# A change to a kernel

A Trainium2 kernel in raw Bass. Each change is traced through the code before it is run; then its result is given, and at the end why.

## The inputs

The reference program's inputs, by name, type and shape:

~~~text
x: float32 [128, 32, 128]
ctx_1024: float32 [128, 257, 128]
mask_BxSxS2_ik1: int32 [128, 32, 257]
L0_xattn_Wq: float32 [128, 128]
L0_xattn_bq: float32 [128]
L0_xattn_Wk: float32 [128, 128]
L0_xattn_bk: float32 [128]
L0_xattn_Wv: float32 [128, 128]
L0_xattn_bv: float32 [128]
L0_xattn_Wo: float32 [128, 128]
L0_xattn_bo: float32 [128]
L0_attn_w_q: float32 [128, 128]
L0_attn_w_k: float32 [128, 32]
L0_attn_w_v: float32 [128, 32]
L0_attn_w_o: float32 [128, 128]
L0_ffn_Wg: float32 [128, 8]
L0_ffn_W1: float32 [8, 128, 256]
L0_ffn_W2: float32 [8, 256, 128]
~~~

## The kernel

This version passes the check below. Parts that the changes do not touch are left out, as marked.

~~~python
from contextlib import ExitStack
import numpy as np
import concourse.bass as bass
from concourse import mybir
F32 = mybir.dt.float32
I32 = mybir.dt.int32
F32R = mybir.dt.float32r
BF16 = mybir.dt.bfloat16
ALU = mybir.AluOpType
ACT = mybir.ActivationFunctionType
AX_X = mybir.AxisListType.X
P = 128
# ... lines 13 to 16 left out
BIG = float(2.0 ** 100)
EPS = 1e-5
DENSE = 16
SORTED = 16
SLOTS = (SORTED * P + 8 * (P - 1)) // P
ROW = 2 * P + 2
NOWHERE = 1 << 16
def shape_constants(B, S):
    c = np.arange(P)
    one = np.float32
    out = {}
    out["ident"] = np.eye(P, dtype=one)
    out["headmask"] = (((c % 32) // HD)[:, None] == np.arange(4)[None, :]).astype(one)
    f = (c % HD) % 4
    inv = (1.0 / np.float32(10000.0) ** (np.arange(4, dtype=one) * 2.0 / HD)).astype(one)
    ang = (np.arange(S, dtype=one)[None, :] * inv[f][:, None]).astype(one)
    sign = np.where(c % HD < 4, -1.0, 1.0).astype(one)[:, None]
    out["rope"] = np.concatenate([np.cos(ang), np.sin(ang) * sign], axis=1).astype(one)
    e, t = c % 8, c // 8
    same = e[:, None] == e[None, :]
    out["same_expert"] = same.astype(one)
    out["earlier_tile"] = (same & (t[:, None] < t[None, :])).astype(one)
    head = c // HD
    out["head16"] = (head[:, None] == np.arange(16)[None, :]).astype(one)
    out["same_query"] = (c[:, None] % SQ == c[None, :] % SQ).astype(one)
    i, k = np.arange(SORTED), np.arange(SLOTS)
    reset = np.broadcast_to((np.arange(8 * SORTED) % SORTED != 0), (P, 8 * SORTED))
# ... lines 44 to 50 stand in the diff
_CONSTS = ["ident", "headmask", "rope", "same_expert", "earlier_tile", "rank", "head16", "same_query", "sorting"]
def perceiver_block(nc, x, ctx_in, mask, Wq, bq, Wk, bk, Wv, bv, Wo, bo,
                    w_q, w_k, w_v, w_o, Wg, W1, W2,
                    c_ident, c_head, c_rope, c_same, c_earlier, c_rank, c_head16, c_query, c_sort, out):
    NB, S, D = x.shape
    S2 = ctx_in.shape[1]
    T = NB * S
    NT = T // P
    KC = (S2 - 1) // P
    E, F = Wg.shape[1], W1.shape[2]
    FC = F // P
    CAP = max(1, T // E)
    assert (D, S, NB % BT, S2 - KC * P, E) == (P, SQ, 0, 1, 8)
    SCALE = 1.0 / float(np.sqrt(np.float32(HD)))
    HALVES = NT // 16
    NP = NB // 2
    KEYS = KC * P
    LATE = DENSE // 4
    assert NT == DENSE + SORTED and E * SORTED == P
    with ExitStack() as ctx:
        def sb(name, shape, dt=F32):
            return ctx.enter_context(nc.sbuf_tensor(name, shape, dt))
# ... lines 73 to 77 left out
        psum = [banks01[0][:, :], banks01[1][:, :]] + [EB[:, k, :] for k in range(NG)] \
# ... lines 79 to 82 left out
        same = sb("same", [P, P])
# ... lines 84 to 102 left out
        wqk = sb("wqk", [P, 4, P])
        wg_s = sb("wg_s", [P, E])
        X = sb("X", [P, NT, P])
        QT = sb("QT", [P, T])
        OT = sb("OT", [P, T])
        stats = sb("stats", [P, NT, 6])
        mv = sb("mv", [P, NT, 2])
        std = sb("std", [P, NT])
        rstd = sb("rstd", [P, NT])
        shift = sb("shift", [P, NT])
        STAT = sb("STAT", [P, NT, BT, 2, NG])
        ML = sb("ML", [P, NT], I32)
        MLB = sb("MLB", [P, NT])
        VL = sb("VL", [P, P])
        xn = sb("xn", [P, 2, 4, P])
        xg = sb("xg", [P, 2, 512])
        XV = sb("XV", [P, 4, 2, P])
        xt = XV[:, :, 0, :]
        KB = sb("KB", [P, 4, BT, NG, SQ])
# ... lines 122 to 133 stand in the diff
        KLT = sbc("KLT", [P, NB])
        KLB = sbc("KLB", [P, NB, 16])
        DIFF = sbc("DIFF", [P, 2, 4, NT, NG])
        MIN = sbc("MIN", [P, 4, NT, NG])
        TOTAL = sbc("TOTAL", [P, 4, NT, NG])
        COEF = sbc("COEF", [P, 2, NT, 4 * NG])
        VLT = sbc("VLT", [P, NT, P])
        OC = sbc("OC", [P, 2, BT * P])
        CX = sbc("CX", [P, 4, 2, KEYS // 32, 32])
        MK = sbc("MK", [P, 4, 2, KEYS], I32)
        MZ = sbc("MZ", [P, 4, 2, KEYS], BF16)
        CT = sbc("CT", [P, 2, 2 * KEYS])
        KS = sbc("KS", [P, 2, 2 * KEYS])
        VT = sbc("VT", [P, 4, 2 * KEYS])
        QB = sbc("QB", [P, 2, BT, 4, SQ])
        PR = sbc("PR", [P, BT, NG, KEYS])
        PT = sbc("PT", [P, 2, 2, NG, KEYS])
        cross.close()
        W1H = sb("W1H", [P, E, F], F32R)
# ... lines 153 to 155 left out
        PAY = sb("PAY", [P, SORTED, ROW])
        QKR = sb("QKR", [P, 4, 2, P])
# ... lines 158 to 167 left out
        XSL = sb("XSL", [P, SLOTS - SORTED, ROW])
        GROUPS = [0, 1, 4, 8, 12, 16, SLOTS]
        def row(t):
            return PAY[:, t, :] if t < SORTED else XSL[:, t - SORTED, :]
# ... lines 172 to 180 left out
        HST = xg[:, :, :].rearrange("p a c -> p (a c)")[:, 0:3 * F].rearrange("p (t f) -> p t f", t=3)
        CNT, CUM, FULL = (xt[:, k, :].rearrange("p (e i) -> p e i", e=E) for k in range(3))
        TILES = sb("TILES", [P, 3, E])
        SLOTF = sb("SLOTF", [P, SORTED])
        SLOT = sb("SLOT", [P, SORTED], I32)
        PAST = sb("PAST", [1, SLOTS, E])
        OWNF = sb("OWNF", [1, SLOTS])
        OWN = sb("OWN", [1, SLOTS], I32)
        SPREAD = TQ
        RTO = xg
        OTP = SX
        ELAST = DIFF[:, 1, :, :, :]
        CLAST = xt[:, 0, :]
        CLT = xt[:, 1, :]
        v_last = nc.dram_tensor("v_last", (NB, P), F32, kind="Internal").ap()
        rows_in = nc.dram_tensor("rows_in", (SLOTS * P, ROW), F32, kind="Internal").ap()
        assert NB == P
        PRB = sb("PRB", [P, NT, E])
        rmx = sb("rmx", [P, NT])
# ... lines 200 to 208 stand in the diff
        KEY = sb("KEY", [P, NT, E])
        RT = sb("RT", [P, NT, E])
        any_ = sb("any_", [P, NT])
        GATE = sb("GATE", [P, NT, E])
        HT = [[TQ[:, FC * k + j, :, :].rearrange("p w c -> p (w c)") for j in range(FC)] for k in range(2)]
        KEPT = [[OT[:, e * 512:(e + 1) * 512] for e in range(E)],
                [(KB if e < 4 else QD)[:, e % 4, :, :, :].rearrange("p b h q -> p (b h q)") for e in range(E)],
                [(SX if e < 4 else SP)[:, e % 4, :, :].rearrange("p b k -> p (b k)") for e in range(E)],
                [QT[:, e * 512:(e + 1) * 512] for e in range(E)]]
        NLX = 4
        ld_x = [sem(f"ld_x{j}") for j in range(NLX)]
        ld_q = sem("ld_q")
        ld_wx = sem("ld_wx")
        ld_s = sem("ld_s")
        ld_ffn = sem("ld_ffn")
        dve_c = sem("dve_c")
        n0_std = sem("n0_std")
        n0_rstd = sem("n0_rstd")
        n0_xn = sem("n0_xn")
# ... lines 228 to 327 left out
        t_pe = sem("t_pe")
        t_dve = sem("t_dve")
# ... lines 330 to 332 left out
        f_y = sem("f_y")
        f_keep = sem("f_keep")
        f_late = sem("f_late")
        fill_ok = sem("fill_ok")
        filled = sem("filled")
        pay_x = sem("pay_x")
        s_gate = sem("s_gate")
        s_slot = sem("s_slot")
        s_own = sem("s_own")
        sent = sem("sent")
        ld_w = sem("ld_w")
        ld_row = [sem(f"ld_row{k}") for k in range(len(GROUPS) - 1)]
        s_t = sem("s_t")
        s_xt = sem("s_xt")
        s_h = sem("s_h")
        s_g = sem("s_g")
        s_y = sem("s_y")
        s_f = sem("s_f")
        st_row = sem("st_row")
        st_out = sem("st_out")
# ... lines 353 to 359 stand in the diff
        def pair(i, r):
            return 4 * i + r, r % 4, 2 * i + r // 2
        def step_range(eng, step):
            for p in range(8):
                step(p // 4, p % 4)
            with eng.Fori(2, NP // 4 - 1) as i:
                for r in range(4):
                    step(i, r)
            for p in range(NP - 4, NP):
                step(p // 4, p % 4)
        def static(t):
            return isinstance(t, int)
        def pipeline(eng, stages, n, width, lags):
            def step(t, j):
                for lag, body in stages:
                    if not isinstance(t, int) or 0 <= t - lag < n:
                        body(t - lag, (j - lag) % width)
            fill = width * ((lags + width - 1) // width + 1)
            for t in range(fill):
# ... lines 379 to 385 left out
        def mm(o, l, r, start=True, stop=True):
            return nc.tensor.matmul(o, l, r, start=start, stop=stop, skip_group_check=True)
# ... lines 388 to 391 left out
        small_s = [(sw_q, w_q), (sw_k, w_k), (sw_v, w_v), (same, c_same), (earlier, c_earlier),
                   (rank, c_rank), (wg_s, Wg), (sort_c, c_sort)]
# ... lines 394 to 397 left out
        def _(sp):
# ... lines 399 to 403 left out
            def load_pair(p, k, first):
# ... lines 405 to 414 left out
                for e in range(2):
                    sp.dma_start(MK[:, k, e, :], mask[bass.ds(2 * p + e, 1), :, 0:KEYS]
                                 .broadcast_to([4, SQ, KEYS])).then_inc(ld_mask[k], 16)
# ... lines 418 to 428 left out
            for b in range(BT):
                sp.dma_start(VLT[b * SQ:(b + 1) * SQ, :, :],
                             v_last.rearrange("(i b a) c -> b a i c", b=BT, a=1)[b].broadcast_to([SQ, NT, P]))\
                    .then_inc(ld_vl, 16)
            sp.wait_ge(fill_ok, 2)
            sp.dma_start(rows_in.rearrange("(k p) c -> p k c", p=P),
                         fill[:, :].rearrange("p (a c) -> p a c", a=1).broadcast_to([P, SLOTS, ROW]))\
# ... lines 436 to 445 left out
            own = [sp.value_load(OWN[0:1, t:t + 1], min_val=0, max_val=E - 1) for t in range(SLOTS)]
            sp.wait_ge(f_late, 4 * (E + E // 2))
            for t in range(SLOTS):
                sp.dma_start(expert_w1(t), W1[bass.ds(own[t], 1), :, :].rearrange("a c f -> c (a f)")).then_inc(ld_w, 16)
            sp.wait_ge(sent, 16 * SORTED)
            for k, (a, z) in enumerate(zip(GROUPS, GROUPS[1:])):
                dst = PAY[:, a:z, :] if a < SORTED else XSL[:, a - SORTED:z - SORTED, :]
# ... lines 453 to 457 left out
            sp.wait_ge(st_row, 16 * SLOTS)
        @block.scalar
        def _(act):
# ... lines 461 to 463 left out
            for j, bvec in enumerate((bq, bk, bv)):
# ... lines 465 to 500 left out
            def exponents(i, r, g):
                p, k, t = pair(i, r)
                act.wait_ge(dve_min, 4 * p + (g + 1))
                for e in range(2):
                    b = 2 * (k % 2) + e
                    nc.scalar.activation(PR[:, b, g, :], EB[:, g, e * KEYS:(e + 1) * KEYS], ACT.Exp,
                                         bias=STAT[:, bass.ds(t, 1), b, 1, g:g + 1].rearrange("p a g -> p (a g)"),
                                         scale=-1.0,
                                         accum_out=STAT[:, bass.ds(t, 1), b, 0, g:g + 1]
# ... lines 510 to 528 left out
            def spread(u, j):
# ... lines 530 to 532 left out
                nc.scalar.activation(SPREAD[:, j, :, :].rearrange("p i (h d) -> p (i h) d", d=HD),
                                     COEF[:, 0, 4 * u:4 * u + 4, :].rearrange("p i (h a) -> p (i h) a", a=1)
                                     .broadcast_to([P, 64, HD]), ACT.Copy).then_inc(act_spread, 1)
# ... lines 536 to 580 left out
            def own_keys(t, j):
                act.wait_ge(a_qk, t + 1)
                wait_reuse(act, a_s, t - 3)
                for g in range(NG):
                    rows = slice(g * 32, g * 32 + 32)
                    last = nc.scalar.activation(KB[rows, j, :, g, :],
                                                QKR[rows, j, 1, :].rearrange("p (b k) -> p b k", b=BT), ACT.Copy)
# ... lines 588 to 607 left out
            def gelu(i, e):
                u = i * E + e
                for j in range(FC):
                    act.wait_ge(f_h, u * FC + (j + 1))
                    if j == 0 and not (isinstance(u, int) and u < 2):
                        act.wait_ge(f_y, u - 1)
                    nc.scalar.activation(HT[e % 2][j], psum[2 * (e % 2) + j][:, :], ACT.Gelu)\
                        .then_inc(f_g, 1)
            def keep(i, e):
                act.wait_ge(f_y, i * E + e + 1)
# ... lines 618 to 631 left out
            for t in range(SLOTS + 1):
                if t < SLOTS:
# ... lines 634 to 637 left out
        def _(pool):
# ... lines 639 to 642 left out
            nc.gpsimd.memset(fill[:, ROW - 1:ROW].bitcast(I32), NOWHERE).then_inc(fill_ok, 1)
# ... lines 644 to 647 left out
            nc.gpsimd.tensor_scalar(SEL_Q[:, :], query[:, :], BIG, None, ALU.mult).then_inc(sel_ok, 1)
            def queries_by_head(t, k, first):
                if not first:
                    pool.wait_ge(pe_s, 2 * t - 2)
                nc.gpsimd.tensor_tensor(
                    QB[:, k, :, :, :],
                    QT[:, bass.ds(t * P, P)].rearrange("p (b a q) -> p b a q", b=BT, a=1).broadcast_to([P, BT, 4, SQ]),
                    headmask[:, :].rearrange("p (a h c) -> p a h c", a=1, c=1).broadcast_to([P, BT, 4, SQ]),
                    ALU.mult).then_inc(pool_q, 1)
            def masked_keys(k):
                nc.gpsimd.tensor_scalar(MZ[:, k, :, :], MK[:, k, :, :], 0.0, None, ALU.is_equal).then_inc(pool_m, 1)
            def keep_own(t, k):
                pool.wait_ge(ev_o, 2 * t + 2)
                own = OC[:, k, :].rearrange("p (b h q) -> p b h q", b=BT, h=4)
                nc.gpsimd.tensor_tensor(
                    own, own, headmask[:, :].rearrange("p (a h c) -> p a h c", a=1, c=1).broadcast_to([P, BT, 4, SQ]),
                    ALU.mult).then_inc(pool_c, 1)
                pool.wait_ge(pool_c, 2 * t + 1)
                nc.gpsimd.tensor_tensor(own[:, :, 0:2], own[:, :, 0:2], own[:, :, 2:4], ALU.add).then_inc(pool_c, 1)
                pool.wait_ge(pool_c, 2 * t + 2)
                nc.gpsimd.tensor_tensor(OT[:, bass.ds(t * P, P)].rearrange("p (b q) -> p b q", b=BT),
                                        own[:, :, 0], own[:, :, 1], ALU.add).then_inc(pool_o, 1)
# ... lines 670 to 681 left out
            nc.gpsimd.tensor_tensor(X[:, :, :], X[:, :, :],
                                    BROW[:, :].rearrange("p (a c) -> p a c", a=1).broadcast_to([P, NT, P]),
                                    ALU.add).then_inc(x_biased, 1)
# ... lines 685 to 687 left out
            nc.gpsimd.tensor_tensor(
                KLB[:, :, :], KLT[:, :].rearrange("p (n a) -> p n a", a=1).broadcast_to([P, NB, 16]),
                head16[:, :].rearrange("p (a h) -> p a h", a=1).broadcast_to([P, NB, 16]), ALU.mult)\
                .then_inc(klb_ok, 1)
            pool.wait_ge(ld_ml, 16)
            nc.gpsimd.tensor_scalar(MLB[:, :], ML[:, :], 0.0, BIG, ALU.is_equal, ALU.mult).then_inc(mlb_ok, 1)
# ... lines 694 to 698 left out
            def coefficients(c):
                cs = slice(8 * c, 8 * c + 8)
                pool.wait_ge(m_inv, c + 1)
                for w in range(2):
                    nc.gpsimd.tensor_tensor(COEF[:, w, cs, :].rearrange("p i (g k) -> p k i g", g=NG),
                                            DIFF[:, w, :, cs, :], TOTAL[:, :, cs, :], ALU.mult).then_inc(m_coef, 1)
            def last_values(u, j):
# ... lines 706 to 708 left out
                nc.gpsimd.tensor_tensor(SPREAD[:, 2 + j, :, :].rearrange("p i (h d) -> p (i h) d", d=HD),
                                        VLT[:, 4 * u:4 * u + 4, :].rearrange("p i (h d) -> p (i h) d", d=HD),
                                        COEF[:, 1, 4 * u:4 * u + 4, :].rearrange("p i (h a) -> p (i h) a", a=1)
                                        .broadcast_to([P, 64, HD]), ALU.mult).then_inc(pool_clv, 1)
            def weigh_out(u, j):
                pool.wait_ge(act_r, u + 1)
                wait_reuse(pool, dve_otn, u - 1)
                nc.gpsimd.tensor_tensor(OTP[:, j, :, :].rearrange("p n k -> p (n k)"), OT[:, u * 512:(u + 1) * 512],
                                        RTO[:, j, :], ALU.mult).then_inc(pool_t1, 1)
# ... lines 718 to 728 left out
            def rotate(t, j):
                pool.wait_ge(a_tq, 2 * t + 2)
                wait_reuse(pool, a_s, t - 3)
                nc.gpsimd.tensor_tensor(QKR[:, j, :, :], TQ[:, j, 0::2, :], TQ[:, j, 1::2, :], ALU.add)\
                    .then_inc(a_qk, 1)
            def spread_queries(t, j):
                pool.wait_ge(a_qk, t + 1)
                nc.gpsimd.tensor_tensor(
                    QD[:, j, :, :, :],
                    QKR[:, j, 0, :].rearrange("p (b a q) -> p b a q", b=BT, a=1).broadcast_to([P, BT, 4, SQ]),
                    headmask[:, :].rearrange("p (a h c) -> p a h c", a=1, c=1).broadcast_to([P, BT, 4, SQ]),
                    ALU.mult).then_inc(a_qd, 1)
            def normalise_probs(t, j):
                pool.wait_ge(a_inv, t + 1)
                nc.gpsimd.tensor_tensor(
                    SX[:, j, :, :], SX[:, j, :, :],
                    sinv[:, j, :].rearrange("p (n a) -> p n a", a=1).broadcast_to([P, 16, SQ]),
                    ALU.mult).then_inc(a_pn, 1)
# ... lines 747 to 756 left out
            nc.gpsimd.tensor_copy(PAY[:, :, ROW - 1].bitcast(I32), token_s).then_inc(pay_x, 1)
# ... lines 758 to 762 left out
            for i in range(SORTED):
                nc.gpsimd.indirect_dma_start(rows_in[:, :], bass.IndirectOffsetOnAxis(SLOT[:, i:i + 1], 0),
                                             PAY[:, i, :], None).then_inc(sent, 16)
            for t in range(SLOTS):
                pool.wait_ge(ld_row[group_of(t)], 16)
                pool.wait_ge(s_f, t + 1)
                nc.gpsimd.indirect_dma_start(
                    out.rearrange("b s d -> (b s) d"),
                    bass.IndirectOffsetOnAxis(row(t)[:, ROW - 1:ROW].bitcast(I32), 0),
                    row_out(t), None, bounds_check=T - 1, oob_is_err=False).then_inc(st_row, 16)
        @block.tensor
        def _(pe):
# ... lines 775 to 777 left out
            mm(psum[4][0:1, 0:P], bias[:, 2:3], wo_s[:, :]).then_inc(brow_pe, 1)
            pe.wait_ge(ones_ok, 1)
            pe.wait_ge(brow_ok, 1)
            mm(psum[5][:, 0:P], ones1[0:1, :], brow[0:1, :]).then_inc(brow_all, 1)
# ... lines 782 to 787 left out
            def queries(u, h):
                pe.wait_ge(n0_xt, u + 1)
                wait_reuse(pe, n0_qt, u - 1)
                mm(psum[2 + h][:, :], wq_s[:, :], xg[:, h, :]).then_inc(n0_q, 1)
            pipeline(pe, [(0, turn_norm), (1, queries)], NT // 4, 2, 2)
            def keys(i, r):
# ... lines 794 to 796 left out
                mm(psum[0], wk_s[:, :], CT[:, k % 2, :]).then_inc(pe_k, 1)
            def values(i, r):
# ... lines 799 to 803 left out
                for c in range(2 * KC):
                    last = mm(psum[6][:, c * P:(c + 1) * P], CT[:, k % 2, c * P:(c + 1) * P], wv_s[:, :])
                last.then_inc(pe_v, 1)
            def energies(i, r):
# ... lines 808 to 810 left out
                for g in range(NG):
                    rows = slice(32 * g, 32 * g + 32)
                    mm(EB[:, g, :], SEL_Q[rows, :], MZ[rows, k, :, :].rearrange("p e k -> p (e k)"), stop=False)
# ... lines 814 to 816 left out
                for e in range(2):
                    for g in range(NG):
                        rows = slice(32 * g, 32 * g + 32)
                        cols = slice(e * KEYS, (e + 1) * KEYS)
                        last = mm(EB[:, g, cols],
# ... lines 822 to 835 left out
            def attend(i, r):
# ... lines 837 to 840 left out
                for e in range(2):
                    b = 2 * (k % 2) + e
                    for j in range(KC):
                        for g in range(NG):
                            c = (e * KC + j) * P + 32 * g
                            last = mm(psum[6][32 * g:32 * g + 32, b * P:(b + 1) * P], VT[:, k, c:c + 32],
                                      PT[:, k % 2, e, g, j * P:(j + 1) * P], start=(j == 0), stop=(j == KC - 1))
                    last.then_inc(pe_o, 1)
            def last_energies():
                pe.wait_ge(klb_ok, 1)
                pe.wait_ge(ev_k, NP)
                for t in range(NT):
                    for b in range(BT):
                        n = t * BT + b
                        last = mm(psum[0][32 * b:32 * b + 32, 16 * t:16 * t + 16], QT[:, n * SQ:(n + 1) * SQ],
# ... lines 856 to 879 left out
            mm(psum[4][:, 0:P], CLT, wv_s[:, :]).then_inc(pe_vl, 1)
            mm(psum[5][:, 0:P], wk_s[:, :], CLT).then_inc(pe_kl, 1)
# ... lines 882 to 890 left out
            for k in range(4):
                for b in range(BT):
                    last = mm(psum[2 + k][32 * b:32 * b + 32, 0:NT * 2 * NG],
# ... lines 894 to 913 left out
            def out_project(u, j):
                pe.wait_ge(dve_otn, u + 1)
                wait_reuse(pe, dve_x1, u - 1)
                for i in range(4):
                    last = mm(psum[2 + j][:, i * P:(i + 1) * P],
# ... lines 919 to 933 left out
            def project(t, j):
                pe.wait_ge(a_xt, t + 1)
                wait_reuse(pe, a_tq, 2 * t - 2)
                for w in range(4):
                    last = mm(psum[2 + j % 2][:, w * P:(w + 1) * P], wqk[:, w, :], xt[:, j, :])
                last.then_inc(a_p, 1)
            def self_values(t, j):
                wait_reuse(pe, a_xt, t + 1)
                for b in range(BT):
                    for g in range(NG):
                        last = mm(psum[0][32 * g:32 * g + 32, P + 32 * b:P + 32 * b + 32],
                                  xt[:, j, b * SQ:(b + 1) * SQ], sw_vg[:, g, :])
                last.then_inc(a_v, 1)
            def scores(t, j):
# ... lines 948 to 950 left out
                for b in range(BT):
                    last = mm(psum[4 + j % 2][:, b * P:(b + 1) * P],
# ... lines 953 to 962 left out
            def weigh_values(t, j):
# ... lines 964 to 966 left out
                for b in range(BT):
                    for g in range(4):
                        last = mm(psum[7][32 * g:32 * g + 32, b * SQ:(b + 1) * SQ],
# ... lines 970 to 972 left out
            def project_out(t, j):
                pe.wait_ge(a_so, t + 1)
                mm(psum[7][:, P:2 * P], SO[:, j, :], sw_o[:, :]).then_inc(a_wo, 1)
# ... lines 976 to 979 left out
                wait_reuse(pe, r_xt, u - 1)
                wait_reuse(pe, r_xh, min(u - 1, LATE))
                for j in range(4):
                    pe.wait_ge(r_xn, 4 * u + (j + 1))
                    t = 4 * u + j
                    last = tr(psum[h][:, j * P:(j + 1) * P], PAY[:, t - DENSE, 0:P] if t >= DENSE else xn[:, h, j, :])
                last.then_inc(r_tr, 1)
            def logits(u, h):
                pe.wait_ge(r_xt, u + 1)
                wait_reuse(pe, r_cp, u - 1)
                for j in range(4):
                    last = mm(psum[2 + h][:, j * E:(j + 1) * E], xg[:, h, j * P:(j + 1) * P], wg_s[:, :])
                last.then_inc(r_lg, 1)
            for u in range(NT // 4 + 1):
                if u < NT // 4:
                    turn_router(u, u % 2)
                if u:
                    logits(u - 1, (u - 1) % 2)
            pe.wait_ge(ld_ffn, 32)
            pe.wait_ge(w1_l, 1)
            pe.wait_ge(r_xl, LATE)
            pe.wait_ge(r_cp, NT // 4)
            def hidden(i, e):
                u = i * E + e
                for j in range(FC):
                    if not (isinstance(u, int) and u < 2):
                        pe.wait_ge(f_g, (u - 2) * FC + (j + 1))
                    for k, (w_part, x_part) in enumerate(((W1H, XL), (W1L, XH), (W1H, XH))):
                        last = mm(psum[2 * (e % 2) + j][:, :], w_part[:, e, j * P:(j + 1) * P],
                                  x_part[:, bass.ds(i * 512, 512)], start=(k == 0), stop=(k == 2))
                    last.then_inc(f_h, 1)
            def expand(i, e):
                u = i * E + e
                pe.wait_ge(f_g, u * FC + FC)
                if not (isinstance(u, int) and u < 2):
                    pe.wait_ge(f_keep, u - 1)
                for t in range(4):
                    for j in range(FC):
# ... lines 1018 to 1024 stand in the diff
                    for a in range(HALVES):
# ... lines 1026 to 1032 stand in the diff
                            last = mm(psum[7][:, a:a + 1], earlier[:, :] if c == a else same[:, :],
                                      tot[:, c:c + 1], start=(c == 0), stop=(c == a))
                elif k == nb + 3:
                    for a in range(HALVES):
                        last = tr(psum[6][:, a * P:(a + 1) * P], GT[:, a, :])
                else:
                    own = KEY[:, DENSE:NT, :].rearrange("p i e -> p (i e)")
                    mm(psum[7][:, 0:P], ones_s, own)
                    last = mm(psum[7][:, P:2 * P], before_s, own)
                last.then_inc(t_pe, 1)
            steps = nb + 4
            k = 0
            for u in range(LATE * E):
                if u % E == 0:
                    hidden(u // E, 0)
                if u % E + 1 < E:
                    hidden(u // E, u % E + 1)
                if k < steps:
                    router_step(k)
                    k += 1
                expand(u // E, u % E)
                if k < steps:
                    router_step(k)
                    k += 1
                if u == 20:
                    router_step(steps)
            pe.wait_ge(s_own, 1)
            own = [pe.value_load(OWN[0:1, t:t + 1], min_val=0, max_val=E - 1) for t in range(SLOTS)]
            def turn_rows(t):
                pe.wait_ge(ld_row[group_of(t)], 16)
                if t < 2:
                    pe.wait_ge(s_slot, 1)
                wait_reuse(pe, s_xt, t - 1)
                tr(psum[6 + t % 2][:, 0:P], row(t)[:, 0:P]).then_inc(s_t, 1)
            def hidden_rows(t):
                pe.wait_ge(s_xt, t + 1)
                if t < 4:
                    pe.wait_ge(ld_w, 16 * SLOTS)
                    pe.wait_ge(f_g, LATE * E * FC)
                wait_reuse(pe, s_g, t - 3)
                for j in range(FC):
                    last = mm(psum[t % 4][:, j * P:(j + 1) * P],
                              expert_w1(t)[:, j * P:(j + 1) * P], XST[:, t % 3, :])
                last.then_inc(s_h, 1)
            def expand_rows(t):
                pe.wait_ge(s_g, t + 1)
                if t < 2:
                    pe.wait_ge(f_keep, LATE * E)
                wait_reuse(pe, s_f, t - 1)
                for j in range(FC):
                    last = mm(psum[4 + t % 2][:, 0:P], HST[:, t % 3, j * P:(j + 1) * P],
# ... lines 1084 to 1086 left out
            for t in range(SLOTS + 2):
                if t < SLOTS:
                    turn_rows(t)
                if 0 <= t - 1 < SLOTS:
# ... lines 1091 to 1094 left out
        def _(dve):
            V = nc.vector
            chain = [0]
            def link(ins):
                chain[0] += 1
                ins.then_inc(dve_c, 1)
                dve.wait_ge(dve_c, chain[0])
            def moments_to_rstd(st_sem, rs_sem, count=1, tiles=slice(0, NT), done=None):
                me, mo = stats[:, tiles, 1], stats[:, tiles, 4]
                V.tensor_tensor(mv[:, tiles, 0], me, mo, ALU.add).then_inc(dve_c, 1)
                V.tensor_tensor(mv[:, tiles, 1], me, mo, ALU.subtract).then_inc(dve_c, 1)
                V.tensor_tensor(std[:, tiles], stats[:, tiles, 2], stats[:, tiles, 5], ALU.add).then_inc(dve_c, 1)
                chain[0] += 3
                dve.wait_ge(dve_c, chain[0])
                V.tensor_tensor(mv[:, tiles, 1], mv[:, tiles, 1], mv[:, tiles, 1], ALU.mult).then_inc(dve_c, 1)
                V.tensor_scalar(std[:, tiles], std[:, tiles], 1.0 / D, EPS, ALU.mult, ALU.add).then_inc(dve_c, 1)
                V.tensor_scalar(mv[:, tiles, 0], mv[:, tiles, 0], 0.5, None, ALU.mult).then_inc(dve_c, 1)
                chain[0] += 3
                dve.wait_ge(dve_c, chain[0])
                V.scalar_tensor_tensor(std[:, tiles], mv[:, tiles, 1], 0.25, std[:, tiles], ALU.mult, ALU.add).then_inc(st_sem, 1)
                dve.wait_ge(rs_sem, count)
                link(V.reciprocal(rstd[:, tiles], std[:, tiles]))
                if done is not None:
                    V.scalar_tensor_tensor(shift[:, tiles], mv[:, tiles, 0], -1.0, rstd[:, tiles], ALU.mult, ALU.mult)\
                        .then_inc(done, 1)
            def normalise(dst, src, tile):
# ... lines 1121 to 1127 stand in the diff
                for j in range(4):
                    t = u * 4 + j
                    normalise(xn[:, h, j, :], X[:, t, :], t).then_inc(n0_xn, 1)
            for q in range(NLX):
                dve.wait_ge(ld_x[q], 16)
                with dve.Fori(q * TX // 4, (q + 1) * TX // 4) as i:
                    for j in range(4):
                        V.bn_stats(stats[:, bass.ds(i * 4 + j, 1), :].rearrange("p a s -> p (a s)"),
                                   X[:, bass.ds(i * 4 + j, 1), :].rearrange("p a c -> p (a c)"))\
                            .then_inc(dve_st1, 1)
                dve.wait_ge(dve_st1, (q + 1) * TX)
                moments_to_rstd(n0_std, n0_rstd, q + 1, slice(q * TX, (q + 1) * TX))
                if q == 1:
                    dve.wait_ge(brow_all, 1)
                    V.tensor_copy(BROW[:, :], psum[5][:, 0:P]).then_inc(brow_sp, 1)
                    dve.wait_ge(pe_clt, 1)
                    V.tensor_copy(CLT, psum[6][:, 0:P]).then_inc(dve_clt, 1)
                if q == 0:
                    dve.wait_ge(ld_q, N_Q)
                    V.tensor_scalar(qbias[:, :], bias[:, 0:1], -SCALE, None, ALU.mult).then_inc(n0_bias, 1)
                    dve.wait_ge(brow_pe, 1)
                    V.tensor_tensor(brow[:, :], brow[:, :], psum[4][0:1, 0:P], ALU.add).then_inc(brow_ok, 1)
# ... lines 1150 to 1155 stand in the diff
            qv = sw_q[:, :].rearrange("p (h a f) -> p h a f", h=NG * 4, a=2)
            kv = sw_k[:, :].rearrange("p (k g a f) -> p k g a f", k=NG, g=1, a=2)
            for a in range(2):
                for w, s in ((0, a), (1, 1 - a)):
                    V.tensor_copy(wqk[:, w, :].rearrange("p (h a f) -> p h a f", h=NG * 4, a=2)[:, :, a, :],
                                  qv[:, :, s, :])
                    last = V.tensor_copy(
                        wqk[:, 2 + w, :].rearrange("p (k g a f) -> p k g a f", k=NG, g=4, a=2)[:, :, :, a, :],
                        kv[:, :, :, s, :].broadcast_to([P, NG, 4, 4]))
            last.then_inc(wqk_ok, 1)
            def key_minimum(i, r, g):
                p, k, t = pair(i, r)
                b = 2 * (k % 2)
                if g == 0:
                    dve.wait_ge(pe_s, p + 1)
                V.tensor_reduce(STAT[:, bass.ds(t, 1), b:b + 2, 1, g:g + 1].rearrange("p a b g -> p (a b g)"),
                                EB[:, g, :].rearrange("p (e k) -> p e k", e=2), AX_X, ALU.min).then_inc(dve_min, 1)
            def evac_out(i, r):
                q, k, t = pair(i, r)
# ... lines 1175 to 1217 left out
            V.tensor_scalar(KLT[:, :], psum[5][:, 0:P], bias[:, 1:2], None, ALU.add).then_inc(klt_ok, 1)
# ... lines 1219 to 1225 left out
            for k in range(4):
                V.tensor_tensor(ELAST[:, k, :, :],
                                psum[0].rearrange("p (i g k) -> p k i g", i=NT, g=NG)[:, k],
                                MLB[:, :].rearrange("p (i a) -> p i a", a=1).broadcast_to([P, NT, NG]),
                                ALU.add).then_inc(dve_c, 1)
            chain[0] += 4
            dve.wait_ge(dve_c, chain[0])
            dve.wait_ge(pe_stat, 1)
            for k in range(4):
                V.tensor_tensor(MIN[:, k, :, :], stat[:, k, :, 1, :], ELAST[:, k, :, :], ALU.min).then_inc(dve_c, 1)
            chain[0] += 4
            dve.wait_ge(dve_c, chain[0])
# ... lines 1238 to 1243 left out
            for k in range(4):
                V.tensor_tensor(TOTAL[:, k, :, :], DIFF[:, 0, k, :, :], stat[:, k, :, 0, :], ALU.mult)\
                    .then_inc(dve_c, 1)
            chain[0] += 4
            dve.wait_ge(dve_c, chain[0])
            link(V.tensor_tensor(TOTAL[:, :, :, :], TOTAL[:, :, :, :], DIFF[:, 1, :, :, :], ALU.add))
# ... lines 1250 to 1253 left out
            def add_last(u, j):
# ... lines 1255 to 1257 left out
                V.tensor_tensor(OTP[:, 2 + j, :, :].rearrange("p n k -> p (n k)"),
                                OTP[:, j, :, :].rearrange("p n k -> p (n k)"), psum[j], ALU.add).then_inc(dve_otn, 1)
            def cross_residual(u, j):
                dve.wait_ge(pe_x1, u + 1)
                xi = X[:, 4 * u:4 * u + 4, :].rearrange("p i c -> p (i c)")
                V.tensor_tensor(xi, xi, psum[2 + j], ALU.add).then_inc(dve_x1, 1)
# ... lines 1264 to 1279 left out
            def rotary(t, j):
                dve.wait_ge(a_p, t + 1)
                wait_reuse(dve, a_qk, t - 3)
                for w in range(2):
                    V.tensor_tensor(
# ... lines 1285 to 1287 left out
                        .broadcast_to([P, 2, BT, SQ]), ALU.mult).then_inc(a_tq, 1)
            def shift_scores(t, j):
# ... lines 1290 to 1294 left out
                V.tensor_tensor(SX[:, j, :, :], psum[4 + j % 2][:, :].rearrange("p (n k) -> p n k", n=16),
                                smx[:, j, :].rearrange("p (n a) -> p n a", a=1).broadcast_to([P, 16, SQ]),
                                ALU.subtract).then_inc(a_sx, 1)
            def sum_probs(t, j):
                dve.wait_ge(a_ex, t + 1)
                V.tensor_reduce(ssum[:, j, :], SX[:, j, :, :], AX_X, ALU.add).then_inc(a_sum, 1)
# ... lines 1301 to 1303 left out
            def residual(t, j):
                dve.wait_ge(a_wo, t + 1)
                xi = X[:, bass.ds(t, 1), :].rearrange("p a c -> p (a c)")
                V.tensor_tensor(xi, xi, psum[7][:, P:2 * P], ALU.add).then_inc(a_x2, 1)
# ... lines 1308 to 1317 left out
                for j in range(4):
                    t = u * 4 + j
                    normalise(PAY[:, t - DENSE, 0:P] if t >= DENSE else xn[:, h, j, :], X[:, t, :], t).then_inc(r_xn, 1)
            def keep_logits(u, h):
                dve.wait_ge(r_lg, u + 1)
                V.tensor_copy(PRB[:, u * 4:(u + 1) * 4, :].rearrange("p i e -> p (i e)"),
                              psum[2 + h][:, 0:4 * E]).then_inc(r_cp, 1)
            for u in range(NT // 4 + 2):
                if u < NT // 4:
                    norm_router(u, u % 2)
                if u >= 2:
                    keep_logits(u - 2, u % 2)
            dve.wait_ge(r_cp, NT // 4)
            def over_experts(v):
                return v.rearrange("p (i a) -> p i a", a=1).broadcast_to([P, NT, E])
            link(V.tensor_reduce(rmx[:, :], PRB[:, :, :], AX_X, ALU.max))
            V.tensor_tensor(PRB[:, :, :], PRB[:, :, :], over_experts(rmx[:, :]), ALU.subtract).then_inc(t_act, 1)
            dve.wait_ge(t_exp, 1)
            link(V.tensor_reduce(rmx[:, :], PRB[:, :, :], AX_X, ALU.add))
            link(V.reciprocal(any_[:, :], rmx[:, :]))
# ... lines 1338 to 1361 stand in the diff
                link(V.tensor_scalar(EQ[:, a, :], PRT[:, a, :], thf, 0.0, ALU.is_equal, ALU.add,
                                     accum_out=tot[:, a:a + 1]))
            V.memset(cmpf, 0.0).then_inc(t_dve, 1)
            dve.wait_ge(t_pe, 3 + nb)
            link(V.tensor_copy(need[:, 1:2], need[:, 0:1]))
            link(V.tensor_tensor(need[:, :], need[:, :], psum[7][:, 0:HALVES], ALU.subtract))
            for a in range(HALVES):
                link(V.tensor_tensor_scan(PFX[:, a, :], EQ[:, a, :], zero_row[:, :], 0.0, ALU.add, ALU.add))
                link(V.tensor_scalar(PFX[:, a, :], PFX[:, a, :], need[:, a:a + 1], None, ALU.is_le))
            link(V.tensor_tensor(PFX[:, :, :], PFX[:, :, :], EQ[:, :, :], ALU.mult))
            V.tensor_tensor(GT[:, :, :], GT[:, :, :], PFX[:, :, :], ALU.add).then_inc(t_dve, 1)
            dve.wait_ge(t_pe, 4 + nb)
            link(V.tensor_copy(SEL[:, :, :].rearrange("p i e -> p (i e)"), psum[6][:, 0:HALVES * P]))
            def choose(a, z):
                part = slice(a, z)
                n = z - a
                def over(v):
                    return v[:, part].rearrange("p (i a) -> p i a", a=1).broadcast_to([P, n, E])
                by_rank = rank[:, :].rearrange("p (a e) -> p a e", a=1).broadcast_to([P, n, E])
                key, sel, prb, rt = KEY[:, part, :], SEL[:, part, :], PRB[:, part, :], RT[:, part, :]
                link(V.tensor_tensor(rt, prb, sel, ALU.mult))
                link(V.scalar_tensor_tensor(key, sel, -1.0, rt, ALU.add, ALU.add))
                link(V.tensor_reduce(any_[:, part], key, AX_X, ALU.max))
                link(V.tensor_scalar(rmx[:, part], any_[:, part], 0.0, None, ALU.is_lt))
                link(V.copy_predicated(key, over(rmx).bitcast(I32), prb))
                link(V.tensor_reduce(any_[:, part], key, AX_X, ALU.max))
                link(V.tensor_tensor(key, key, over(any_), ALU.is_equal))
                link(V.tensor_tensor(key, key, by_rank, ALU.mult))
                link(V.tensor_reduce(rmx[:, part], key, AX_X, ALU.max))
                return V.tensor_tensor(key, by_rank, over(rmx), ALU.is_equal)
            def gates(a, z):
                return V.tensor_tensor(GATE[:, a:z, :], KEY[:, a:z, :], PRB[:, a:z, :], ALU.mult)
            choose(DENSE, NT).then_inc(t_dve, 1)
            dve.wait_ge(t_dve, nb + 5)
            link(gates(DENSE, NT))
            def add(i, e, outputs, done):
                for t in range(4):
                    xi = X[:, bass.ds(i * 4 + t, 1), :].rearrange("p a c -> p (a c)")
                    V.scalar_tensor_tensor(xi, outputs[:, t * P:(t + 1) * P],
                                           GATE[:, bass.ds(i * 4 + t, 1), e], xi, ALU.mult, ALU.add)\
                        .then_inc(done, 1)
            V.tensor_reduce(PAY[:, :, 2 * P], GATE[:, DENSE:NT, :], AX_X, ALU.max).then_inc(s_gate, 1)
            dve.wait_ge(t_pe, 5 + nb)
# ... lines 1405 to 1408 left out
            def over_tiles(v):
                return v.rearrange("p (e a) -> p e a", a=1).broadcast_to([P, E, SORTED])
            needed, upto, base = (TILES[:, k, :] for k in range(3))
            link(V.tensor_copy(CNT[:, :, :], counted))
            link(V.tensor_tensor_scan(flat(CUM[:, :, :]), reset_s, flat(CNT[:, :, :]), 0.0, ALU.mult, ALU.add))
            link(V.tensor_tensor(FULL[:, :, :], over_tiles(CUM[:, :, SORTED - 1]),
                                 start_s.rearrange("p (a i) -> p a i", a=1).broadcast_to([P, E, SORTED]), ALU.is_gt))
            link(V.tensor_reduce(needed, FULL[:, :, :], AX_X, ALU.add))
            link(V.tensor_tensor_scan(upto, needed, zero_row[:, 0:E], 0.0, ALU.add, ALU.add))
            link(V.tensor_tensor(base, upto, needed, ALU.subtract))
            link(V.tensor_tensor(CUM[:, :, :], CUM[:, :, :], CNT[:, :, :], ALU.subtract))
            link(V.tensor_tensor(CUM[:, :, :], CUM[:, :, :], earlier_rows, ALU.add))
            link(V.scalar_tensor_tensor(CUM[:, :, :], over_tiles(base), float(P), CUM[:, :, :], ALU.mult, ALU.add))
            link(V.tensor_tensor(CUM[:, :, :], CUM[:, :, :], KEY[:, DENSE:NT, :].rearrange("p i e -> p e i"), ALU.mult))
            link(V.tensor_reduce(SLOTF[:, :], CUM[:, :, :].rearrange("p e i -> p i e"), AX_X, ALU.add))
            V.tensor_copy(SLOT[:, :], SLOTF[:, :]).then_inc(s_slot, 1)
            link(V.tensor_tensor(PAST[:, :, :], upto[0:1].rearrange("p (a e) -> p a e", a=1).broadcast_to([1, SLOTS, E]),
                                 tile_s[0:1].rearrange("p (t a) -> p t a", a=1).broadcast_to([1, SLOTS, E]), ALU.is_le))
            link(V.tensor_reduce(OWNF[:, :], PAST[:, :, :], AX_X, ALU.add))
            V.tensor_scalar(OWN[:, :], OWNF[:, :], float(E - 1), None, ALU.min).then_inc(s_own, 1)
# ... lines 1429 to 1431 left out
            def add_kept(i, e):
# ... lines 1433 to 1435 left out
                add(i, e, KEPT[i][e], f_late)
            def add_rows(t):
                dve.wait_ge(s_y, t + 1)
                V.scalar_tensor_tensor(row_out(t), psum[4 + t % 2][:, 0:P], row(t)[:, 2 * P:2 * P + 1],
                                       row(t)[:, P:2 * P], ALU.mult, ALU.add).then_inc(s_f, 1)
# ... lines 1441 to 1444 left out
            for t in range(SLOTS):
# ... lines 1446 to 1451 left out
def kernel(**inputs):
# ... lines 1453 to 1456 left out
    for name in _INS:
        a = np.ascontiguousarray(inputs[name])
        arrays["in_" + name] = a
        args.append(nc.dram_tensor("in_" + name, a.shape, mybir.dt.from_np(a.dtype), kind="ExternalInput").ap())
    B, S, D = inputs["x"].shape
    table = shape_constants(B, S)
    for name in _CONSTS:
        a = np.ascontiguousarray(table[name])
# ... lines 1465 to 1470 left out
~~~

## The check

Each version is built for the chip and then run in the instruction-level simulator with its race detector on. The run must end, and the outputs must be finite and agree with the reference within bounds. A version can fail by a data race, a semaphore race, a deadlock, NaN or inf, wrong values, a read of memory that it has not written, or a refusal by the build. The simulator fills memory that was never written with NaN and refuses most reads of bytes that still belong to an earlier tile.

## Change 1, to the kernel above

~~~diff
--- before.py
+++ after.py
@@ -44,7 +44,9 @@
     starts = np.broadcast_to(P * i, (P, SORTED))
     tiles = np.broadcast_to(k, (P, SLOTS))
     token = (DENSE + i)[None, :] * P + c[:, None]
-    out["sorting"] = np.concatenate([c[:, None] < c[None, :], np.ones((P, P)), reset, starts, tiles, token],
+    digit = np.concatenate([np.arange(1, 4) * 4 ** r for r in range(14, -1, -1)])
+    digit = np.broadcast_to(digit, (P, digit.size))
+    out["sorting"] = np.concatenate([c[:, None] < c[None, :], np.ones((P, P)), reset, starts, tiles, token, digit],
                                     axis=1).astype(one)
     out["rank"] = np.broadcast_to(8.0 - np.arange(8), (P, 8)).astype(one).copy()
     return out
@@ -122,12 +124,13 @@
         zero_row = sb("zero_row", [P, P])
         warm = sb("warm", [1, 1])
         thr = sb("thr", [P, 1], I32)
-        sort_c = sb("sort_c", [P, 3 * P + 2 * SORTED + SLOTS])
+        sort_c = sb("sort_c", [P, 3 * P + 2 * SORTED + SLOTS + 45])
         fill = sb("fill", [P, ROW])
         before_s, ones_s, reset_s = (sort_c[:, k * P:(k + 1) * P] for k in range(3))
         start_s = sort_c[:, 3 * P:3 * P + SORTED]
         tile_s = sort_c[:, 3 * P + SORTED:3 * P + SORTED + SLOTS]
-        token_s = sort_c[:, 3 * P + SORTED + SLOTS:]
+        token_s = sort_c[:, 3 * P + SORTED + SLOTS:3 * P + 2 * SORTED + SLOTS]
+        digit_s = sort_c[:, 3 * P + 2 * SORTED + SLOTS:]
         cross = ExitStack()
         def sbc(name, shape, dt=F32):
             return cross.enter_context(nc.sbuf_tensor(name, shape, dt))
@@ -200,9 +203,13 @@
         PRT = sb("PRT", [P, HALVES, P])
         assert HALVES == 2
         cmp_, GT, EQ, PFX = (QKR[:, k, :, :] for k in range(4))
-        cnt = sb("cnt", [P, 1])
-        thr_next = sb("thr_next", [P, 1], I32)
-        bit_off = sb("bit_off", [P, 1], I32)
+        cnt = sb("cnt", [P, 3])
+        trial = sb("trial", [P, 3], I32)
+        trial_next = sb("trial_next", [P, 3], I32)
+        digits = sb("digits", [P, 15, 3], I32)
+        above = sb("above", [P, 3])
+        digit = sb("digit", [P, 1])
+        digit_at = sb("digit_at", [P, 1], I32)
         tot = sb("tot", [P, 2])
         need = sb("need", [P, 2])
         SEL = sb("SEL", [P, NT, E])
@@ -353,7 +360,7 @@
         block = ctx.enter_context(nc.Block())
         x_tiles = x.rearrange("(i b) s d -> (b s) i d", b=BT)
         out_tiles = out.rearrange("(i b) s d -> (b s) i d", b=BT)
-        bits = list(range(29, -1, -1))
+        places = list(range(28, -1, -2))
         def wait_reuse(eng, s, v):
             if not (isinstance(v, int) and v <= 0):
                 eng.wait_ge(s, v)
@@ -1018,7 +1025,7 @@
                         last = mm(psum[4 + e % 2][:, t * P:(t + 1) * P], HT[e % 2][j][:, t * P:(t + 1) * P],
                                   w2_s[:, e, j, :], start=(j == 0), stop=(j == FC - 1))
                 last.then_inc(f_y, 1)
-            nb = len(bits)
+            nb = len(places)
             def router_step(k):
                 pe.wait_ge(t_dve, k + 1)
                 if k == 0:
@@ -1026,7 +1033,7 @@
                         last = tr(psum[6][:, a * P:(a + 1) * P],
                                   PRB[:, a * 16:(a + 1) * 16, :].rearrange("p i e -> p (i e)"))
                 elif k <= nb + 1:
-                    last = mm(psum[7][:, 0:1], same[:, :], cnt[:, :])
+                    last = mm(psum[7][:, 0:3], same[:, :], cnt[:, :])
                 elif k == nb + 2:
                     for a in range(HALVES):
                         for c in range(a + 1):
@@ -1121,7 +1128,7 @@
                 return V.tensor_scalar(dst, src,
                                        mv[:, bass.ds(tile, 1), 0], rstd[:, bass.ds(tile, 1)],
                                        ALU.subtract, ALU.mult)
-            link(V.memset(thr[:, :], 1 << bits[0]))
+            link(V.memset(thr[:, :], 0))
             TX = NT // NLX
             def norm_queries(u, h):
                 wait_reuse(dve, n0_tr, u - 1)
@@ -1150,6 +1157,7 @@
                 for u in range(q * TX // 4, (q + 1) * TX // 4):
                     norm_queries(u, u % 2)
             dve.wait_ge(ld_s, N_S)
+            link(V.tensor_copy(digits[:, :, :].rearrange("p r k -> p (r k)"), digit_s))
             dve.wait_ge(zero_ok, 2)
             for g in range(NG):
                 V.tensor_copy(sw_vg[:, g, g * HD:(g + 1) * HD], sw_v[:, g * HD:(g + 1) * HD])
@@ -1338,24 +1346,29 @@
             V.tensor_tensor(PRB[:, :, :], PRB[:, :, :], over_experts(any_[:, :]), ALU.mult).then_inc(t_dve, 1)
             dve.wait_ge(t_pe, 1)
             link(V.tensor_copy(PRT[:, :, :].rearrange("p a t -> p (a t)"), psum[6][:, 0:HALVES * P]))
-            def bit_next(bit):
-                return (1 << bit) >> 1
             prt = PRT[:, :, :].rearrange("p a t -> p (a t)")
             cmpf = cmp_[:, :, :].rearrange("p a t -> p (a t)")
-            for k, bit in enumerate(bits):
-                V.tensor_scalar(cmpf, prt, thr[:, :].bitcast(F32), 0.0, ALU.is_ge, ALU.add,
-                                accum_out=cnt[:, :]).then_inc(t_dve, 1)
-                nxt = V.tensor_scalar(thr_next[:, :], thr[:, :], bit_next(bit), None, ALU.bitwise_xor)
-                nxt.then_inc(dve_c, 1)
-                chain[0] += 1
-                dve.wait_ge(t_pe, 2 + k)
-                link(V.tensor_scalar(bit_off[:, :], psum[7][:, 0:1], CAP - 0.5, float(1 << bit),
-                                     ALU.is_lt, ALU.mult))
-                link(V.tensor_tensor(thr[:, :], thr_next[:, :], bit_off[:, :], ALU.bitwise_xor))
-            nb = len(bits)
+            nb = len(places)
+            for r, place in enumerate(places):
+                now = digits[:, 0, :] if r == 0 else trial[:, :]
+                for k in range(3):
+                    last = V.tensor_scalar(cmpf, prt, now[:, k:k + 1].bitcast(F32), 0.0, ALU.is_ge, ALU.add,
+                                           accum_out=cnt[:, k:k + 1])
+                last.then_inc(t_dve, 1)
+                if r + 1 < nb:
+                    link(V.tensor_tensor(trial_next[:, :], thr[:, :].broadcast_to([P, 3]), digits[:, r + 1, :],
+                                         ALU.bitwise_xor))
+                dve.wait_ge(t_pe, 2 + r)
+                link(V.tensor_scalar(above[:, :], psum[7][:, 0:3], CAP - 0.5, 0.0, ALU.is_ge, ALU.add,
+                                     accum_out=digit[:, :]))
+                link(V.tensor_scalar(digit_at[:, :], digit[:, :], float(1 << place), None, ALU.mult))
+                if r + 1 < nb:
+                    link(V.tensor_tensor(trial[:, :], trial_next[:, :], digit_at[:, :].broadcast_to([P, 3]),
+                                         ALU.bitwise_xor))
+                link(V.tensor_tensor(thr[:, :], thr[:, :], digit_at[:, :], ALU.bitwise_xor))
             thf = thr[:, :].bitcast(F32)
             V.tensor_scalar(GT[:, :, :].rearrange("p a t -> p (a t)"), prt, thf, 0.0, ALU.is_gt, ALU.add,
-                            accum_out=cnt[:, :]).then_inc(t_dve, 1)
+                            accum_out=cnt[:, 0:1]).then_inc(t_dve, 1)
             dve.wait_ge(t_pe, 2 + nb)
             link(V.tensor_scalar(need[:, 0:1], psum[7][:, 0:1], -1.0, float(CAP), ALU.mult, ALU.add))
             for a in range(HALVES):
~~~

### Trace

1. The hunks, in order.
- Constants: "sorting" gains 45 columns `digit`, with `token` before them.
- `sort_c` grows by 45 columns. `token_s` gets an end and `digit_s` is the tail.
- `cnt` becomes [P,3]. `trial`, `trial_next`, `digits`, `above`, `digit`, `digit_at` replace `thr_next`, `bit_off`.
- `bits` (30) becomes `places` (15).
- PE: `nb` is 15, and the count matmul writes `psum[7][:, 0:3]`.
- DVE: `thr` starts at 0, `digits` is copied from `digit_s` after `ld_s`, and the search takes three counts a round. `GT` accumulates into `cnt[:, 0:1]`.

2. Do the constants fit their slices? `np.arange(1, 4) * 4 ** r` for r = 14 to 0 gives 15 x 3 = 45 values. SLOTS = (2048 + 1016) // 128 = 23. The columns are 384 + 16 + 23 + 16 + 45, equal to the new `sort_c` width. `token_s` covers 16 columns and `digit_s` 45. The largest value is 3 * 2^28, exact in fp32, so the copy to I32 is exact. This closes.

3. Does the digit search compute the old threshold? Round 0, place 28: trials are 1, 2, 3 times 2^28, and each count asks how many probabilities are at or above the trial. Counts fall as the trial rises, so the sum of `above` is the digit. `digit_at` = digit * 2^28, at most 805306368, exact. XOR into empty bit positions equals addition. Round 7 uses place 14, round 14 uses place 0 with trials thr^1, thr^2, thr^3. The range 0 to 2^30 - 1 is the old one, and no trial is a NaN pattern. The arithmetic closes.

4. Do the semaphores count through? `t_dve` is 1 after the probabilities, 2 to 16 for the rounds, 17 for `GT`, 18 for the memset, 19 for the final `GT` add and 20 after `choose`, which is `nb + 5`. PE step k waits k + 1: step 0 for 1, step 15 for 16, step 16 for 17, step 19 for 20. DVE waits `t_pe` at 2 + r, then 17, 18, 19, 20. On PE `steps` = 19, two per `u`, so the loop finishes them at u = 9, and `router_step(steps)` follows at u = 20. No wait lacks its increment in the printed lines.

5. Can PE read `cnt` before columns 0 and 1 land? Only the third instruction increments. The three stand on one DVE queue, which the Trainium skill on TensorE and queues calls strict FIFO. The printed `last.then_inc(wqk_ok, 1)` uses the same form. Each round's next writes to `cnt` follow `dve.wait_ge(t_pe, 2 + r)`, so PE has finished reading.

6. Do three back-to-back writes to `cmpf` matter? Nothing reads those bytes, and all three writers are DVE. The Trainium skill on VectorE says the next op does not start until the pipe empties, but warns that this does not make a read after a write safe. There is no read here. A small doubt about the detector stays.

7. Is each new operand chained? `trial_next`, `above` with `digit`, `digit_at`, `trial` and `thr` are each under `link`. The next round reads `trial` after its link. XOR operands are all I32 in SBUF. The `above` instruction has one PSUM input. `psum[7]` is rewritten only after `t_dve` of the next round, which follows the linked read. At step 16 the matmul reads old `cnt` columns 1 and 2, which were written, and only column 0 is used. All legal.

8. Who owns the bytes of `digits` from its write to its read? The copy is `link(V.tensor_copy(digits..., digit_s))` right after `dve.wait_ge(ld_s, N_S)`, before `key_minimum` and the whole cross attention. The reads are in the router search, near the end. The declaration `digits = sb("digits", [P, 15, 3], I32)` stands after `cross.close()`. The stack `cross` holds `KLT` through `PT`; closing it releases their bytes to later `sb` calls such as `W1H`, `PAY`, `QKR`. So names after the close may sit on bytes that `PR`, `PT` and the rest use during cross attention. `thr`, `zero_row` and `sort_c`, written early and read late, are declared before `cross`. The replaced `thr_next` and `bit_off` stood after it, but were written only in the router.

9. Does `digits` lie within the cross extent? With KEYS = 256 (two times KEYS fills a 512-column bank), the cross tensors sum to: 512 + 8192 + 4096 + 2048 + 2048 + 4096 + 16384 + 4096 + 8192 + 8192 + 4096 + 4096 + 4096 + 8192 + 4096 + 16384 + 16384 = 115200 bytes. `PT` is the last 16384, from 98816. After the close, the printed names give `W1H` 8192 (F = 256), `PAY` 16512, `QKR` 4096, `XSL` 7224, about 1.1 KB of slot tables, `PRB` and `PRT` 1024 each: about 39 KB. The omitted lines plausibly hold `W1L`, `XH`, `XL`, `TQ`, `QD`, `SX`, `SP` at 8192 each, about 57 KB, putting `digits` near 98 to 105 KB. That is inside 115200, around `PT`. The exact address cannot be formed, since those declarations are left out; it would need over 70 KB of omitted tensors to clear the region.

10. What follows from the overlap? `attend` reads `PT` per pair, so it is written repeatedly after the copy. Its writers depend on energies and on `dve_min`: `act.wait_ge(dve_min, 4 * p + (g + 1))` gates `PR`, and `PT` holds the transposed probabilities. DVE issues `dve_min` only after the linked copy, so for `PR` or `PT` the writes are ordered and no race need be reported. Buffers filled early by DMA, such as `MK`, could race instead, but they lie lower. On a chip the router would then read attention probabilities as `digits[:, 0, :]` and `digits[:, r + 1, :]`. Trials become fp32 probability bit patterns, XORed into later trials, while `thr` still gathers place values. Counts are taken at wrong levels, `thr` is wrong, and the expert selection differs. Comparisons yield 0 or 1, so outputs stay finite.

11. Space: growth is around 400 bytes plus padding; the total cannot be formed.

12. Weighing: counts, semaphores and search arithmetic close. The leading fault, on the guessed sizes, is that `digits` is filled before cross attention in bytes handed back by `cross.close()`. Its likely neighbour is `PT`, whose writes are ordered after the copy, so on a chip the forecast is finite wrong routing. A race is the second possibility, and a pass stays possible if the omitted allocations place it beyond the region.

Verdict before the run: it gives wrong values (chance of passing: 22 in 100).

### Result

The version failed with a data race.

~~~text
RaceCondition: Single-core race (core 0)
WRITE(QKR) without proper synchronization with prior op WRITE(QKR) which is DVE instruction #1146, but this WRITE is only synchronized with DVE instructions through #1145.
Prior Instruction I-8830 : DVE TensorScalarPtr wait:S[dve_c]>=61 out=[dt.float32@QKR_set:[[1024, 128], [1, 256]], dt.float32@cnt_set:[[3, 128], [1, 1]]] in=[dt.float32@PRT_set:[[256, 128], [1, 256]], dt.float32@digits_set:[[45, 128], [1, 1]], 0] op0=AluOpType.is_ge reverse0=False op1=AluOpType.add reverse1=False apply_transpose=False is_tensor_scalar_addr=False is_scalar_tensor_tensor=False is_tensor_tensor_scan=False negate_second_output=False 
Current Instruction I-8831 : DVE TensorScalarPtr out=[dt.float32@QKR_set:[[1024, 128], [1, 256]], dt.float32@cnt_set+1:[[3, 128], [1, 1]]] in=[dt.float32@PRT_set:[[256, 128], [1, 256]], dt.float32@digits_set+1:[[45, 128], [1, 1]], 0] op0=AluOpType.is_ge reverse0=False op1=AluOpType.add reverse1=False apply_transpose=False is_tensor_scalar_addr=False is_scalar_tensor_tensor=False is_tensor_tensor_scan=False negate_second_output=False 
~~~

## Trying a fix

The message names two writes of QKR: I-8830, DVE #1146, counts into cnt column 0, and I-8831 into column 1. The latter is synchronized only through #1145. Both take `cmpf`, QKR slot 0, as output. Change 1 put `last = V.tensor_scalar(cmpf, ...` in a loop of three, and only the third increments `t_dve`; queue order does not order such a write after the earlier one. Each must complete before the next, so `link` after the first two supplies this without new scratch; the third is covered by `t_pe`. A second point: `digits` is declared after `cross.close()` but filled before cross attention, so whether its bytes belong to a cross tensor until then depends on the left-out sizes. Filling it just before the search costs no space; `sort_c`, its source, is declared before `cross`.

~~~diff
--- before.py
+++ after.py
@@ -1158,5 +1158,4 @@
                     norm_queries(u, u % 2)
             dve.wait_ge(ld_s, N_S)
-            link(V.tensor_copy(digits[:, :, :].rearrange("p r k -> p (r k)"), digit_s))
             dve.wait_ge(zero_ok, 2)
             for g in range(NG):
@@ -1347,4 +1346,5 @@
             dve.wait_ge(t_pe, 1)
             link(V.tensor_copy(PRT[:, :, :].rearrange("p a t -> p (a t)"), psum[6][:, 0:HALVES * P]))
+            link(V.tensor_copy(digits[:, :, :].rearrange("p r k -> p (r k)"), digit_s))
             prt = PRT[:, :, :].rearrange("p a t -> p (a t)")
             cmpf = cmp_[:, :, :].rearrange("p a t -> p (a t)")
@@ -1355,4 +1355,6 @@
                     last = V.tensor_scalar(cmpf, prt, now[:, k:k + 1].bitcast(F32), 0.0, ALU.is_ge, ALU.add,
                                            accum_out=cnt[:, k:k + 1])
+                    if k < 2:
+                        link(last)
                 last.then_inc(t_dve, 1)
                 if r + 1 < nb:
~~~

Each of the first two counts now completes before the next writes `cmpf`, and the third reaches the next round through `t_dve` and `t_pe`. `link` keeps `dve_c` and `chain` equal, and no `t_dve` count moves. The later copy fills `digits` after cross attention and stands before its first read. No space is added. What remains is a fault in the search that the race hid, or a left-out line that reuses `sort_c`; neither looks likely. Chance of passing: 86 in 100.

The patched version passed the check.

The pass confirms that ordering the three writes of `cmpf` ends the reported race and that the rest of the search holds under the check; the patched version was not run on a chip. The planes `GT` and `EQ`, which no printed line uses during the search, could perhaps have taken two outputs instead. The later copy into `digits` rests on a guess at left-out sizes, and no run tested it alone.

## Why change 1 failed

The rule comes from the race detector: two VectorE writes to the same bytes need a completion wait or an explicit drain between them, whether or not anything reads the bytes. Before the change, `cmpf` was written once a round, and `dve.wait_ge(t_pe, 2 + k)` closed each round after PE had waited on `t_dve`.

A chip would likely give the same result for these writes (not run), so the two `link` calls probably change no value there and serve the check. No printed line reads the comparison values, the counts go to separate `cnt` columns, and the Trainium skill's PSUM page calls the VectorE queue strict FIFO.

The trace in hindsight. Step 6 went wrong. It found the three writes and dismissed them: "Nothing reads those bytes, and all three writers are DVE." It assumed that a write after a write on one engine needs a wait only when someone reads the bytes. The printed code spoke against that: the old loop separated its `cmpf` writes by `dve.wait_ge(t_pe, 2 + k)`, and the unwaited batches, such as those in `moments_to_rstd`, write disjoint slices. Step 5's analogy with `last.then_inc(wqk_ok, 1)` has that same limit, because the copies before it fill separate parts of `wqk`. It supports the `cnt` columns, not the shared `cmpf`.

Steps 8 to 10 and 12 made an overlap of `digits` with `PT` the leading fault, on guessed sizes for tensors whose declarations are left out. The message reports no such fault, and the patched version moved the copy past cross attention in the same patch. The runs shown therefore do not confirm that corruption. Step 12's "race" as second possibility did not point at `cmpf`.

To carry over. When one instruction becomes several in a loop for the sake of `accum_out`, check the discarded main output too: under this race detector, successive DVE writes to the same scratch bytes need a wait or an explicit drain between them, or separate bytes, even if nothing reads them.
